# A change to a kernel

A Trainium2 kernel in raw Bass. Each change is traced through the code before it is run; then its result is given, and at the end why.

## The inputs

From the reference program:

~~~python
kernel_name = 'mk_decoder_preln_d1_seqx_r2_945b1c'
~~~

The reference program's inputs, by name, type and shape:

~~~text
x: float32 [4, 1024, 512]
ctx_1024: float32 [4, 64, 512]
mask_Bx1xSxS2_ik1: int32 [4, 1, 1024, 64]
L0_attn_W_qkv: float32 [512, 1536]
L0_attn_W_out: float32 [512, 512]
L0_attn_b_out: float32 [512]
L0_xattn_Wq: float32 [512, 512]
L0_xattn_bq: float32 [512]
L0_xattn_Wk: float32 [512, 512]
L0_xattn_bk: float32 [512]
L0_xattn_Wv: float32 [512, 512]
L0_xattn_bv: float32 [512]
L0_xattn_Wo: float32 [512, 512]
L0_ffn_w1: float32 [512, 2048]
L0_ffn_b1: float32 [2048]
L0_ffn_w2: float32 [2048, 512]
L0_ffn_b2: float32 [512]
~~~

## The kernel

This version passes the check below. Parts that the changes do not touch are left out, as marked.

~~~python
import concourse.bass as bass
from concourse import mybir
from contextlib import ExitStack
P = 128
BATCH, SEQ, E = 4, 1024, 512
EC = E // P
TILE = 512
NB = TILE // P
TILES = BATCH * SEQ // TILE
TILES_PER_BATCH = SEQ // TILE
KEYS = 64
HEADS, HEAD_DIM = 16, 32
PAIRS = HEADS // 2
HEADS_PER_CHUNK = P // HEAD_DIM
FF = 2048
FC = FF // P
LN_EPS = 1e-5
DEN_EPS = 1e-6
SELF_SCALE = float(E) ** -0.5
CROSS_SCALE = float(HEAD_DIM) ** -0.5
MASKED = -3.0e38
STAGES = 3
VALUE_BANK = (1, 2, 3, 4)
SCORE_BANK = (0, 1, 2, 3, 5, 6, 7, 0)
OUT_BANK = (3, 4, 5, 1)
BLOCK_BANK = (6, 7, 0, 2)
PROJ_BANK = (3, 4, 5, 1)
FIRST_BANK = (4, 5, 6, 7)
LN3_BANK = (7, 5, 6, 4)
def decoder_layer_program(nc, x, ctxT, mask, wqkvT, woutT, b_out, xwqT, bq, xwkT, bk, xwvT, bv, xwoT,
                          w1, b1, w2, b2, out):
    fp32, fp32r, i32 = mybir.dt.float32, mybir.dt.float32r, mybir.dt.int32
    ALU, ACT, AX = mybir.AluOpType, mybir.ActivationFunctionType, mybir.AxisListType
    def product(pe, out_ap, lhs, rhs, start, stop):
        pe.matmul(out_ap, lhs[1], rhs[0], start=start, stop=False)
        pe.matmul(out_ap, lhs[0], rhs[1], start=False, stop=False)
        return pe.matmul(out_ap, lhs[0], rhs[0], start=False, stop=stop)
    def f(ap):
        return ap.bitcast(fp32)
    def cols(n, width=P):
        return slice(n * width, (n + 1) * width)
    x_blocks = x.rearrange("b (n p) e -> (b n) p e", p=P)
    out_blocks = out.rearrange("b (n p) e -> (b n) p e", p=P)
    x2_dram = nc.dram_tensor("x2_dram", (TILES * NB, P, E), fp32).ap()
    keys_dram = nc.dram_tensor("keys_dram", (BATCH, P, EC * KEYS), fp32).ap()
    values_dram = nc.dram_tensor("values_dram", (BATCH, P, E), fp32).ap()
    whole = ExitStack()
    with whole:
        def names(stack):
            def sb(name, shape, dt=fp32):
                return stack.enter_context(nc.sbuf_tensor(name, shape, dt))
            def pair(name, shape):
                return sb(name + "_hi", shape, fp32r), sb(name + "_lo", shape, fp32r)
            def sem(name):
                return stack.enter_context(nc.semaphore(name))
            return sb, pair, sem
        def at(hl, *index):
            return tuple(part[(slice(None),) + index] for part in hl)
        sb, pair, sem = names(whole)
        bank = [whole.enter_context(nc.psum_tensor(f"bank{i}", [P, TILE], fp32)) for i in range(8)]
        ident = sb("ident", [P, P])
        resid = sb("resid", [P, 2, NB, E])
        zn = sb("zn", [P, NB, E])
        zT = pair("zT", [P, EC, TILE])
        w1_raw = sb("w1_raw", [P, STAGES, EC, P])
        w2_raw = sb("w2_raw", [P, STAGES, E])
        stats = sb("stats", [P, NB, 6])
        mv1, mv2, mv3 = sb("mv1", [P, NB, 2]), sb("mv2", [P, NB, 2]), sb("mv3", [P, NB, 2])
        ve1, ve2, ve3 = sb("ve1", [P, NB]), sb("ve2", [P, NB]), sb("ve3", [P, NB])
        rstd1, rstd2, rstd3 = sb("rstd1", [P, NB]), sb("rstd2", [P, NB]), sb("rstd3", [P, NB])
        minus_half = sb("minus_half", [P, NB])
        x_loaded = [sem(f"x_loaded{i}") for i in range(NB)]
        x2_stored = [sem(f"x2_stored{i}") for i in range(NB)]
        x2_loaded = [sem(f"x2_loaded{i}") for i in range(NB)]
        w1_loaded = [sem(f"w1_loaded{i}") for i in range(STAGES)]
        w2_loaded = [sem(f"w2_loaded{i}") for i in range(STAGES)]
        ln1, ln2, ln3 = (tuple(sem(f"{n}_{what}") for what in ("stats", "mv", "ve", "rstd", "ready"))
                         for n in ("ln1", "ln2", "ln3"))
        z1_ready, z2_ready, z3_ready = ln1[4], ln2[4], ln3[4]
        z1T_done, z1T_hi, z1T_lo = sem("z1T_done"), sem("z1T_hi"), sem("z1T_lo")
        z2T_done, z2T_hi, z2T_lo = sem("z2T_done"), sem("z2T_hi"), sem("z2T_lo")
        z3T_done, z3T_hi, z3T_lo = sem("z3T_done"), sem("z3T_hi"), sem("z3T_lo")
        filled = sem("filled")
        def chunks(ap):
            return ap.rearrange("p (c t) -> p c t", c=EC)
        def norm_stats(dve, rows_of, mv, ln, t):
            for i in range(NB):
                dve.bn_stats(stats[:, i, :], rows_of(i)).then_inc(ln[0], 1)
            dve.wait_ge(ln[0], NB * (t + 1))
            dve.nop(nofuse=True)
            for i in range(NB):
                dve.bn_aggr(mv[:, i, :], stats[:, i, :]).then_inc(ln[1], 1)
        def norm_rstd(pool, mv, ve, rstd, ln, t):
            pool.wait_ge(ln[1], NB * (t + 1))
            pool.nop(nofuse=True)
            pool.tensor_scalar(ve[:, :], mv[:, :, 1], LN_EPS, None, ALU.add).then_inc(ln[2], 1)
            pool.wait_ge(ln[2], t + 1)
            pool.tensor_tensor(rstd[:, :], ve[:, :], minus_half[:, :], ALU.pow).then_inc(ln[3], 1)
        def norm_rows(dve, rows_of, mv, rstd, ln, t):
            dve.wait_ge(ln[3], t + 1)
            for i in range(NB):
                dve.tensor_scalar(zn[:, i, :], rows_of(i), mv[:, i, 0:1], rstd[:, i:i + 1],
                                  ALU.subtract, ALU.mult).then_inc(ln[4], 1)
        def transposed_rows(pe, ready, t, i, to_bank, done):
            pe.wait_ge(ready, NB * t + i + 1)
            for c in range(EC):
                last = pe.transpose(bank[to_bank][:, cols(c)], zn[:, i, cols(c)], ident[:, :])
            last.then_inc(done, 1)
        def transpose_high(act, i, from_bank, done, made, t):
            act.wait_ge(done, NB * t + i + 1)
            act.activation(zT[0][:, :, cols(i)], chunks(bank[from_bank][:, :]), ACT.Copy).then_inc(made, 1)
        def transpose_low(dve, i, from_bank, hi_made, made, t):
            dve.wait_ge(hi_made, NB * t + i + 1)
            dve.tensor_tensor(zT[1][:, :, cols(i)], chunks(bank[from_bank][:, :]), f(zT[0][:, :, cols(i)]),
                              ALU.subtract).then_inc(made, 1)
        def load_ff_weights(sp, c):
            s = c % STAGES
            sp.dma_start(w1_raw[:, s, :, :], w1[:, cols(c)].rearrange("(c p) n -> p c n", p=P)
                         ).then_inc(w1_loaded[s], 16)
            sp.dma_start(w2_raw[:, s, :], w2[cols(c), :]).then_inc(w2_loaded[s], 16)
        def load_x2(sp, t, slot, i):
            sp.dma_start(resid[:, slot, i, :], x2_dram[t * NB + i, :, :]).then_inc(x2_loaded[i], 16)
        layer = ExitStack()
        with layer:
            sb, pair, sem = names(layer)
            wqk = pair("wqk", [P, EC, E])
            wvo = pair("wvo", [P, EC, E])
            wq = pair("wq", [P, EC, E])
            wo = pair("wo", [P, EC, E])
            x_in = sb("x_in", [P, NB, E])
            bq_col = sb("bq_col", [P, EC])
            bout_row = sb("bout_row", [P, E])
            causal = sb("causal", [P, P])
            kb = pair("kb", [P, EC, P])
            vb = pair("vb", [P, PAIRS, P])
            kv_stored = sem("kv_stored")
            def load_x(sp, t, i):
                sp.dma_start(x_in[:, i, :], x_blocks[t * NB + i, :, :]).then_inc(x_loaded[i], 16)
            setup = ExitStack()
            with setup:
                sb, pair, sem = names(setup)
                RAWS, PARTS = 2 * NB, 8
                part = pair("part", [P, PARTS, E])
                ctx_raw = sb("ctx_raw", [P, EC, BATCH, KEYS])
                ctx2 = pair("ctx2", [P, EC, BATCH, 2, KEYS])
                keysT = sb("keysT", [P, BATCH, EC, KEYS])
                values = sb("values", [P, BATCH, E])
# ... lines 148 to 158 left out
                def raw(n):
                    return resid[:, n % RAWS // NB, n % NB, :]
                CHUNKS = [wqkvT[h * E + c * P:h * E + (c + 1) * P, :] for c in range(EC) for h in (0, 1)]
                for c in range(EC):
                    CHUNKS += [wqkvT[2 * E + c * P:2 * E + (c + 1) * P, :], woutT[cols(c), :]]
                CHUNKS += [w[cols(c), :] for w in (xwkT, xwvT, xwqT, xwoT) for c in range(EC)]
                FOLDED = 24
                TARGET = [at(part, n % PARTS) for n in range(FOLDED)]
                TARGET += [at(w, c) for w in (wq, wo) for c in range(EC)]
                with nc.Block() as block:
                    @block.sync
# ... lines 170 to 191 left out
                        def split_high(n):
                            act.wait_ge(raw_loaded[n % RAWS], 16 * (n // RAWS + 1))
                            if PARTS <= n < FOLDED:
                                act.wait_ge(part_used, (n - PARTS) // 2 + 1)
                            act.activation(TARGET[n][0], raw(n), ACT.Copy).then_inc(split_hi, 1)
                        def evacuate_high(hl, banks, done, made):
                            act.wait_ge(done, 1)
                            for m in range(EC):
                                act.activation(hl[0][:, m, :], bank[banks + m][:, :], ACT.Copy).then_inc(made, 1)
# ... lines 201 to 223 left out
                    def _(dve):
                        def split_low(n):
                            dve.wait_ge(split_hi, n + 1)
                            dve.tensor_tensor(TARGET[n][1], raw(n), f(TARGET[n][0]), ALU.subtract
                                              ).then_inc(split_lo, 1)
                        def evacuate_low(hl, banks, hi, made):
                            for m in range(EC):
                                dve.wait_ge(hi, m + 1)
                                dve.tensor_tensor(hl[1][:, m, :], bank[banks + m][:, :], f(hl[0][:, m, :]),
                                                  ALU.subtract).then_inc(made, 1)
# ... lines 234 to 251 left out
                        for b in range(BATCH):
                            dve.tensor_tensor(values[:, b, :], bank[4 + b][:, :], bv_row[:, :], ALU.add
                                              ).then_inc(values_out, 1)
                        for i in range(NB):
                            transpose_low(dve, i, i, z1T_hi, z1T_lo, 0)
                    @block.gpsimd
                    def _(pool):
                        pool.memset(ident[:, :], 0.0).then_inc(filled, 1)
                        pool.memset(causal[:, :], 0.0).then_inc(filled, 1)
                        pool.memset(minus_half[:, :], -0.5).then_inc(filled, 1)
                        for part_ in (*kb, *vb):
                            pool.memset(f(part_[:, :, :]), 0.0).then_inc(filled, 1)
                        pool.wait_ge(filled, 7)
                        pool.affine_select(out=ident[:, :], in_=ident[:, :], compare_op=ALU.not_equal, fill=1.0,
                                           base=0, pattern=[[-1, P]], channel_multiplier=1).then_inc(shaped, 1)
                        pool.affine_select(out=causal[:, :], in_=causal[:, :], compare_op=ALU.is_ge, fill=MASKED,
                                           base=0, pattern=[[-1, P]], channel_multiplier=1).then_inc(shaped, 1)
                        norm_rstd(pool, mv1, ve1, rstd1, ln1, 0)
# ... lines 270 to 276 left out
                    def _(pe):
                        def fold(first_chunk, banks, done):
                            for c in range(EC):
                                n = first_chunk + 2 * c
                                pe.wait_ge(split_lo, n + 2)
                                for m in range(EC):
                                    last = product(pe, bank[banks + m][:, :], at(part, n % PARTS, cols(m)),
                                                   at(part, (n + 1) % PARTS), c == 0, c == EC - 1)
                                last.then_inc(part_used if c < EC - 1 else done, 1)
                                if c == EC - 1:
                                    pe.wait_ge(done, 1)
# ... lines 288 to 292 left out
                        for c in range(EC):
                            pe.wait_ge(split_lo, 16 + c + 1)
                            for m in range(EC):
                                last = product(pe, bank[m][:, 0:BATCH * KEYS], at(part, (16 + c) % PARTS, cols(m)),
                                               at(ctx2, c, slice(None), 0), c == 0, c == EC - 1)
                        last.then_inc(keys_done, 1)
                        pe.wait_ge(wvo_lo, EC)
                        for c in range(EC):
                            pe.wait_ge(split_lo, 20 + c + 1)
                            for b in range(BATCH):
                                last = product(pe, bank[4 + b][:, :], at(ctx2, c, b), at(part, (20 + c) % PARTS),
                                               c == 0, c == EC - 1)
                        last.then_inc(values_done, 1)
                        pe.wait_ge(shaped, 2)
                        pe.wait_ge(keys_out, EC)
                        for i in range(NB):
                            transposed_rows(pe, z1_ready, 0, i, i, z1T_done)
            both = ExitStack()
            with both:
                sb, pair, sem = names(both)
                yv = pair("yv", [P, EC, TILE])
                qo = pair("qo", [P, EC, TILE])
                attn = pair("attn", [P, 4, TILE])
                act_in = sb("act_in", [P, 3, TILE])
                mask_i = sb("mask_i", [P, TILE], i32)
                mask_f = sb("mask_f", [P, TILE])
                keys_now = sb("keys_now", [P, EC, KEYS])
                values_now = sb("values_now", [P, E])
                prob = sb("prob", [P, NB, P])
                probT = pair("probT", [P, TILE])
                nmax, nbias = sb("nmax", [P, NB]), sb("nbias", [P, NB])
                sums, den, rden = sb("sums", [P, NB]), sb("den", [P, NB]), sb("rden", [P, NB])
                mask_loaded, mask_ready = sem("mask_loaded"), sem("mask_ready")
                y_done, s1_done, v_done, pT_done, pv_done = (
                    sem("y_done"), sem("s1_done"), sem("v_done"), sem("pT_done"), sem("pv_done"))
                q_done, s2_done, o_done, proj_done = sem("q_done"), sem("s2_done"), sem("o_done"), sem("proj_done")
                y_hi, v_hi, pT_hi, q_hi, o_hi = sem("y_hi"), sem("v_hi"), sem("pT_hi"), sem("q_hi"), sem("o_hi")
                y_lo, v_lo, pT_lo, q_lo, o_lo = sem("y_lo"), sem("v_lo"), sem("pT_lo"), sem("q_lo"), sem("o_lo")
                s1_masked, s1_max, s1_bias, s1_exp, s1_den, s1_rden, prob_ready = (
                    sem("s1_masked"), sem("s1_max"), sem("s1_bias"), sem("s1_exp"), sem("s1_den"),
                    sem("s1_rden"), sem("prob_ready"))
                s2_masked, attn_full, attn_lo = sem("s2_masked"), sem("attn_full"), sem("attn_lo")
                kv_loaded, kv_hi, kv_ready = sem("kv_loaded"), sem("kv_hi"), sem("kv_ready")
                x_biased, x1_ready, x2_ready = sem("x_biased"), sem("x1_ready"), sem("x2_ready")
                BLOCKS = []
                for h in range(HEADS_PER_CHUNK):
                    r = cols(h, HEAD_DIM)
                    BLOCKS.append((tuple(k[r, :, cols(h % 2, KEYS)] for k in kb), keys_now[r, :, :]))
                for h in range(HEADS_PER_CHUNK):
                    r = cols(h % 2, KEYS)
                    BLOCKS.append((
                        tuple(v[r, :, :].rearrange("p (m o) n -> p m o n", o=2)[:, :, h // 2, cols(h, HEAD_DIM)]
                              for v in vb),
                        values_now[r, :].rearrange("p (m h e) -> p m h e", m=EC, e=HEAD_DIM)[:, :, h, :]))
                def pipeline(engine, step):
                    step(0, None, 0)
                    step(1, 0, 1)
                    with engine.Fori(0, (TILES - 2) // 2) as n:
                        for u in range(2):
                            step(2 * n + u + 2, 2 * n + u + 1, u)
                    step(None, TILES - 1, 0)
                def first(t):
                    return isinstance(t, int) and t == 0
                with nc.Block() as block:
                    @block.sync
                    def _(sp):
                        def load_mask(t):
                            for d in range(2):
                                sp.dma_start(mask_i[d * KEYS:(d + 1) * KEYS, :], mask[t, :, :]
                                             ).then_inc(mask_loaded, 16)
                        def load_kv(t):
                            batch = t // TILES_PER_BATCH
                            sp.dma_start(keys_now[:, :, :].rearrange("p c k -> p (c k)"), keys_dram[batch, :, :]
                                         ).then_inc(kv_loaded, 16)
                            sp.dma_start(values_now[:, :], values_dram[batch, :, :]).then_inc(kv_loaded, 16)
                        sp.wait_ge(kv_stored, 32)
                        load_kv(0)
                        load_mask(0)
                        with sp.Fori(0, TILES - 1) as t:
                            for i in range(NB):
                                sp.wait_ge(x1_ready, NB * t + i + 1)
                                load_x(sp, t + 1, i)
                            sp.wait_ge(kv_ready, len(BLOCKS) * (t + 1))
                            load_kv(t + 1)
                            sp.wait_ge(mask_ready, t + 1)
                            load_mask(t + 1)
                        for i in range(NB):
                            sp.wait_ge(x1_ready, NB * (TILES - 1) + i + 1)
                            sp.dma_start(x_in[:, i, :], x2_dram[i, :, :]).then_inc(x_loaded[i], 16)
                        for c in range(STAGES):
                            load_ff_weights(sp, c)
                    @block.gpsimd
                    def _(pool):
                        def silu_low(b, j):
                            pool.wait_ge(attn_full, PAIRS * b + j + 1)
                            pool.tensor_tensor(attn[1][:, j % 4, :], act_in[:, j % 3, :], f(attn[0][:, j % 4, :]),
                                               ALU.subtract).then_inc(attn_lo, 1)
                        def step(a, b, par):
                            if a is not None and not first(a):
                                norm_rstd(pool, mv1, ve1, rstd1, ln1, a)
                            if a is None:
                                norm_rstd(pool, mv3, ve3, rstd3, ln3, 0)
                            if b is not None:
                                for j in range(4):
                                    silu_low(b, j)
                            if a is not None:
                                pool.wait_ge(z1_ready, NB * (a + 1))
                                for i in range(NB):
                                    pool.tensor_tensor(x_in[:, i, :], x_in[:, i, :], bout_row[:, :], ALU.add
                                                       ).then_inc(x_biased, 1)
                            if b is not None:
                                for j in range(4, 8):
                                    silu_low(b, j)
                            if a is not None:
                                norm_rstd(pool, mv2, ve2, rstd2, ln2, a)
                        pipeline(pool, step)
                    @block.scalar
                    def _(act):
                        def y_high(a, m):
                            act.wait_ge(y_done, EC * a + m + 1)
                            act.activation(yv[0][:, m, :], bank[4 + m][:, :], ACT.Copy).then_inc(y_hi, 1)
                        def v_high(a, i):
                            act.wait_ge(v_done, NB * a + i + 1)
                            act.activation(yv[0][:, i, :], bank[VALUE_BANK[i]][:, :], ACT.Copy).then_inc(v_hi, 1)
                        def o_high(b, m):
                            act.wait_ge(o_done, EC * b + m + 1)
                            act.activation(qo[0][:, m, :], bank[OUT_BANK[m]][:, :], ACT.Copy).then_inc(o_hi, 1)
# ... lines 420 to 424 left out
                        def step(a, b, par):
                            if b is not None:
                                act.wait_ge(kv_loaded, 32 * (b + 1))
                                for (hi, _), source in BLOCKS:
                                    act.activation(hi, source, ACT.Copy).then_inc(kv_hi, 1)
                                for m in range(EC):
                                    act.wait_ge(q_done, EC * b + m + 1)
                                    act.activation(qo[0][:, m, :], bank[m][:, :], ACT.Identity,
                                                   bias=bq_col[:, m:m + 1]).then_inc(q_hi, 1)
                            if a is not None and not first(a):
                                for i in range(NB):
                                    transpose_high(act, i, 4 + i, z1T_done, z1T_hi, a)
                            if b is not None:
                                for j in range(4):
                                    silu(b, j)
                            if a is not None:
                                for m in range(EC):
                                    y_high(a, m)
                                act.wait_ge(s1_bias, a + 1)
                                for i in range(NB):
                                    act.activation(prob[:, i, :], prob[:, i, :], ACT.Exp, bias=nbias[:, i:i + 1],
                                                   scale=SELF_SCALE, accum_out=sums[:, i:i + 1]
                                                   ).then_inc(s1_exp, 1)
                                v_high(a, 0)
                                v_high(a, 1)
                            if b is not None:
                                if a is None:
                                    for i in range(NB):
                                        transpose_high(act, i, FIRST_BANK[i], z3T_done, z3T_hi, 0)
                                o_high(b, 0)
                                o_high(b, 1)
                                silu(b, 4)
                                silu(b, 5)
                            if a is not None:
                                act.wait_ge(pT_done, a + 1)
                                act.activation(probT[0][:, :], bank[1][:, :], ACT.Copy).then_inc(pT_hi, 1)
                            if b is not None:
                                silu(b, 6)
                                silu(b, 7)
                            if a is not None:
                                v_high(a, 2)
                                v_high(a, 3)
                            if b is not None:
                                o_high(b, 2)
                                o_high(b, 3)
                            if a is not None:
                                for i in range(NB):
                                    transpose_high(act, i, BLOCK_BANK[i], z2T_done, z2T_hi, a)
                            if b is not None:
                                for i in range(NB):
                                    act.wait_ge(x2_ready, NB * b + i + 1)
                                    act.dma_start(x2_dram[b * NB + i, :, :], resid[:, 1 - par, i, :]
                                                  ).then_inc(x2_stored[i], 16)
# ... lines 478 to 480 left out
                    def _(dve):
                        def low(hl, m, from_bank, hi_made, made, value):
                            dve.wait_ge(hi_made, value)
                            dve.tensor_tensor(hl[1][:, m, :], bank[from_bank][:, :], f(hl[0][:, m, :]),
                                              ALU.subtract).then_inc(made, 1)
                        def v_low(a, i):
                            low(yv, i, VALUE_BANK[i], v_hi, v_lo, NB * a + i + 1)
                        def o_low(b, m):
                            low(qo, m, OUT_BANK[m], o_hi, o_lo, EC * b + m + 1)
                        def q_low(b, m):
                            dve.wait_ge(q_hi, EC * b + m + 1)
                            dve.scalar_tensor_tensor(qo[1][:, m, :], bank[m][:, :], bq_col[:, m:m + 1],
                                                     f(qo[0][:, m, :]), ALU.add, ALU.subtract).then_inc(q_lo, 1)
                        def mask_scores(b, j):
                            dve.wait_ge(s2_done, PAIRS * b + j + 1)
# ... lines 496 to 499 left out
                        def x1_rows(i, par):
                            return resid[:, par, i, :]
                        def step(a, b, par):
                            if a is not None and not first(a):
                                for i in range(NB):
                                    dve.wait_ge(x_loaded[i], 16 * (a + 1))
                                dve.nop(nofuse=True)
                                norm_stats(dve, lambda i: x_in[:, i, :], mv1, ln1, a)
                            if a is None:
                                for i in range(NB):
                                    dve.wait_ge(x_loaded[i], 16 * (TILES + 1))
                                norm_stats(dve, lambda i: x_in[:, i, :], mv3, ln3, 0)
                            if b is not None:
                                dve.wait_ge(mask_loaded, 32 * (b + 1))
                                dve.tensor_scalar(mask_f[:, :], mask_i[:, :], 0.0, None, ALU.not_equal
                                                  ).then_inc(mask_ready, 1)
                                dve.wait_ge(kv_hi, len(BLOCKS) * (b + 1))
                                for (hi, lo), source in BLOCKS:
                                    dve.tensor_tensor(lo, source, f(hi), ALU.subtract).then_inc(kv_ready, 1)
                                q_low(b, 0)
                                q_low(b, 1)
                            if a is not None and not first(a):
                                dve.wait_ge(z2T_done, NB * a)
                                norm_rows(dve, lambda i: x_in[:, i, :], mv1, rstd1, ln1, a)
                            if a is None:
                                dve.wait_ge(z2T_done, NB * TILES)
                                norm_rows(dve, lambda i: x_in[:, i, :], mv3, rstd3, ln3, 0)
                            if b is not None:
                                q_low(b, 2)
                                q_low(b, 3)
                            if a is not None and not first(a):
                                for i in range(NB):
                                    transpose_low(dve, i, 4 + i, z1T_hi, z1T_lo, a)
                            if b is not None:
                                dve.wait_ge(mask_ready, b + 1)
                                for j in range(4):
                                    mask_scores(b, j)
                            if a is not None:
                                for m in range(EC):
                                    low(yv, m, 4 + m, y_hi, y_lo, EC * a + m + 1)
                                dve.wait_ge(s1_done, a + 1)
                                for i in range(NB):
                                    dve.tensor_tensor(prob[:, i, :], bank[0][:, cols(i)], causal[:, :], ALU.add
                                                      ).then_inc(s1_masked, 1)
                                dve.wait_ge(s1_masked, NB * (a + 1))
                                dve.reduce_max(nmax[:, :], prob[:, :, :], AX.X, negate=True).then_inc(s1_max, 1)
                                dve.wait_ge(s1_max, a + 1)
                                dve.tensor_scalar(nbias[:, :], nmax[:, :], SELF_SCALE, None, ALU.mult
                                                  ).then_inc(s1_bias, 1)
                                v_low(a, 0)
                                v_low(a, 1)
                                dve.wait_ge(s1_exp, NB * (a + 1))
                                dve.tensor_scalar(den[:, :], sums[:, :], DEN_EPS, None, ALU.add).then_inc(s1_den, 1)
                                dve.wait_ge(s1_den, a + 1)
                                dve.reciprocal(rden[:, :], den[:, :]).then_inc(s1_rden, 1)
                                dve.wait_ge(s1_rden, a + 1)
                                for i in range(NB):
                                    dve.tensor_scalar(prob[:, i, :], prob[:, i, :], rden[:, i:i + 1], None, ALU.mult
                                                      ).then_inc(prob_ready, 1)
                            else:
                                for i in range(NB):
                                    transpose_low(dve, i, FIRST_BANK[i], z3T_hi, z3T_lo, 0)
                            if b is not None:
                                o_low(b, 0)
                                o_low(b, 1)
                                for j in range(4, 7):
                                    mask_scores(b, j)
                            if a is not None:
                                dve.wait_ge(pT_hi, a + 1)
                                dve.tensor_tensor(probT[1][:, :], bank[1][:, :], f(probT[0][:, :]), ALU.subtract
                                                  ).then_inc(pT_lo, 1)
                            if b is not None:
                                mask_scores(b, 7)
                            if a is not None:
                                v_low(a, 2)
                                v_low(a, 3)
                                dve.wait_ge(x_biased, NB * (a + 1))
                                for i in range(NB):
# ... lines 578 to 580 left out
                                    dve.tensor_tensor(x1_rows(i, par), bank[BLOCK_BANK[i]][:, :], x_in[:, i, :],
                                                      ALU.add).then_inc(x1_ready, 1)
                                dve.wait_ge(x1_ready, NB * (a + 1))
                                dve.nop(nofuse=True)
# ... lines 585 to 596 left out
                            def second_residual(i):
                                dve.wait_ge(proj_done, NB * b + i + 1)
                                dve.tensor_tensor(resid[:, 1 - par, i, :], bank[PROJ_BANK[i]][:, :],
                                                  resid[:, 1 - par, i, :], ALU.add).then_inc(x2_ready, 1)
                            if b is not None:
                                for i in range(3):
# ... lines 603 to 611 left out
                    def _(pe):
                        def project(to_bank, lhs, rhs, done):
                            for c in range(EC):
                                last = product(pe, bank[to_bank][:, :], lhs(c), rhs(c), c == 0, c == EC - 1)
                            last.then_inc(done, 1)
                        def value_rows(i):
                            project(VALUE_BANK[i], lambda c: at(zT, c, cols(i)), lambda c: at(wvo, c), v_done)
                        def cross_scores(m):
                            rows = [cols(n, 2 * HEAD_DIM) for n in range(2)]
                            for hl_k, hl_q in ((1, 0), (0, 1), (0, 0)):
                                for n, r in enumerate(rows):
                                    last = pe.matmul(bank[SCORE_BANK[2 * m + n]][:, :], kb[hl_k][r, m, :],
                                                     qo[hl_q][r, m, :], start=(hl_k, hl_q) == (1, 0),
                                                     stop=(hl_k, hl_q) == (0, 0))
                                    if (hl_k, hl_q) == (0, 0):
                                        last.then_inc(s2_done, 1)
                        def cross_output(b, m):
                            pe.wait_ge(attn_lo, PAIRS * b + 2 * m + 2)
                            for n in range(2):
                                j = 2 * m + n
                                last = product(pe, bank[OUT_BANK[m]][:, :], at(vb, j), at(attn, j % 4),
                                               n == 0, n == 1)
                            last.then_inc(o_done, 1)
                        def output_rows(b, i):
                            for c in range(EC):
                                if i == 0 and c > 0:
                                    pe.wait_ge(o_lo, EC * b + c + 1)
                                last = product(pe, bank[PROJ_BANK[i]][:, :], at(qo, c, cols(i)), at(wo, c),
                                               c == 0, c == EC - 1)
                            last.then_inc(proj_done, 1)
                        def step(a, b, par):
                            if b is not None:
                                pe.wait_ge(z2T_lo, NB * (b + 1))
                                for m in range(EC):
                                    if m == 1 and not first(b):
                                        pe.wait_ge(x2_ready, NB * b)
                                    project(m, lambda c: at(wq, c, cols(m)), lambda c: at(zT, c), q_done)
                            if a is not None and not first(a):
                                for i in range(NB):
                                    transposed_rows(pe, z1_ready, a, i, 4 + i, z1T_done)
                            if b is not None:
                                pe.wait_ge(kv_ready, len(BLOCKS) * (b + 1))
                                for m in range(2):
                                    pe.wait_ge(q_lo, EC * b + 2 * m + 2)
                                    cross_scores(m)
                            if a is not None:
                                pe.wait_ge(z1T_lo, NB * (a + 1))
                                for m in range(EC):
                                    project(4 + m, lambda c: at(wqk, c, cols(m)), lambda c: at(zT, c), y_done)
                                if b is not None:
                                    pe.wait_ge(s2_masked, PAIRS * b + 4)
                                value_rows(0)
                                pe.wait_ge(y_lo, EC * (a + 1))
                                for i in range(NB):
                                    for c in range(EC):
                                        last = product(pe, bank[0][:, cols(i)], at(yv, c, cols(i)),
                                                       at(zT, c, cols(i)), c == 0, c == EC - 1)
                                last.then_inc(s1_done, 1)
                                value_rows(1)
                            else:
                                for i in range(NB):
                                    transposed_rows(pe, z3_ready, 0, i, FIRST_BANK[i], z3T_done)
                                pe.wait_ge(s2_masked, PAIRS * b + 4)
                            if b is not None:
                                if a is None:
                                    pe.wait_ge(z3T_lo, NB)
                                cross_output(b, 0)
                                cross_output(b, 1)
                                if a is not None:
                                    pe.wait_ge(s1_masked, NB * (a + 1))
                                cross_scores(2)
                                cross_scores(3)
                            if a is not None:
                                pe.wait_ge(prob_ready, NB * (a + 1))
                                pe.wait_ge(v_lo, NB * a + 2)
                                for i in range(NB):
                                    last = pe.transpose(bank[1][:, cols(i)], prob[:, i, :], ident[:, :])
                                last.then_inc(pT_done, 1)
                                if b is not None:
                                    pe.wait_ge(o_lo, EC * b + 2)
                                value_rows(2)
                                value_rows(3)
                                pe.wait_ge(pT_lo, a + 1)
                                if b is not None:
                                    pe.wait_ge(s2_masked, PAIRS * (b + 1))
                                for i in range(NB):
                                    if i >= 2:
                                        pe.wait_ge(v_lo, NB * a + i + 1)
                                    product(pe, bank[BLOCK_BANK[i]][:, :], at(probT, cols(i)), at(yv, i), True, True
                                            ).then_inc(pv_done, 1)
                            if b is not None:
                                cross_output(b, 2)
                                cross_output(b, 3)
                                for i in range(3):
                                    output_rows(b, i)
                            if a is not None:
                                for i in range(NB):
                                    transposed_rows(pe, z2_ready, a, i, BLOCK_BANK[i], z2T_done)
                            if b is not None:
                                output_rows(b, 3)
                        pipeline(pe, step)
        feed = ExitStack()
        with feed:
            sb, pair, sem = names(feed)
            w1p = pair("w1p", [P, EC, FF])
            w2p = pair("w2p", [P, FC, E])
            b1_col = sb("b1_col", [P, FC])
            b2_row = sb("b2_row", [P, E])
            hid = pair("hid", [P, 4, TILE])
            gelu_out = sb("gelu_out", [P, 2, TILE])
            out_stored = [sem(f"out_stored{i}") for i in range(NB)]
            b_loaded, x2_biased = sem("b_loaded"), sem("x2_biased")
            w1_hi, w1_lo, w2_hi, w2_lo = sem("w1_hi"), sem("w1_lo"), sem("w2_hi"), sem("w2_lo")
            up_done, hid_full, hid_lo, out_ready = sem("up_done"), sem("hid_full"), sem("hid_lo"), sem("out_ready")
            down_done, rows_done = sem("down_done"), sem("rows_done")
            DOWNS = FC - 1
            def feed_tiles(engine, step):
                step(0, True, 0)
                with engine.Fori(0, (TILES - 2) // 2) as n:
                    for u in range(2):
                        step(2 * n + u + 1, True, 1 - u)
                step(TILES - 1, False, 1)
            def splits_weights(t):
                return isinstance(t, int) and t == 0
            with nc.Block() as block:
                @block.sync
                def _(sp):
                    def step(t, more, par):
                        if splits_weights(t):
                            sp.dma_start(b1_col[:, :], b1).then_inc(b_loaded, 16)
                            sp.dma_start(b2_row[:, :], b2.partition_broadcast(P)).then_inc(b_loaded, 16)
                            for i in range(NB):
                                sp.wait_ge(x2_stored[i], 16 * TILES)
                                load_x2(sp, 0, 0, i)
                            for c in range(STAGES, FC):
                                sp.wait_ge(w1_lo, c - STAGES + 1)
                                sp.wait_ge(w2_lo, c - STAGES + 1)
                                load_ff_weights(sp, c)
                                if c == 6:
                                    sp.wait_ge(x2_biased, NB)
                                    for i in range(NB):
                                        load_x2(sp, 1, 1, i)
                        elif more:
                            for i in range(NB):
                                sp.wait_ge(out_stored[i], 16 * t)
                                load_x2(sp, t + 1, 1 - par, i)
                        for i in range(NB):
                            sp.wait_ge(out_ready, NB * t + i + 1)
                            sp.dma_start(out_blocks[t * NB + i, :, :], resid[:, par, i, :]
                                         ).then_inc(out_stored[i], 16)
# ... lines 762 to 765 left out
                def _(pool):
                    def add_bias(t, slot):
# ... lines 768 to 771 left out
                        for i in range(NB):
                            pool.tensor_tensor(resid[:, slot, i, :], resid[:, slot, i, :], b2_row[:, :], ALU.add
                                               ).then_inc(x2_biased, 1)
                    def split_w2(c):
# ... lines 776 to 781 left out
                    def step(t, more, par):
                        if splits_weights(t):
                            for c in range(FC):
                                split_w2(c)
                                if c == 3:
                                    add_bias(0, 0)
                        if more:
                            norm_rstd(pool, mv3, ve3, rstd3, ln3, t + 1)
                            add_bias(t + 1, 1 - par)
# ... lines 791 to 793 left out
                def _(act):
                    def split_w1(c):
                        act.wait_ge(w1_loaded[c % STAGES], 16 * (c // STAGES + 1))
                        act.activation(w1p[0][:, :, cols(c)], w1_raw[:, c % STAGES, :, :], ACT.Copy
                                       ).then_inc(w1_hi, 1)
                    def step(t, more, par):
                        for c in range(FC):
                            if splits_weights(t) and c + 2 < FC:
                                split_w1(c + 2)
                            act.wait_ge(up_done, FC * t + c + 1)
                            if c >= 4:
                                act.wait_ge(down_done, DOWNS * t + c - 3)
                            act.activation(hid[0][:, c % 4, :], bank[4 + c % 3][:, :], ACT.Gelu,
                                           bias=b1_col[:, c:c + 1])
                            if c >= 2:
                                act.wait_ge(hid_lo, FC * t + c - 1)
                            act.activation(gelu_out[:, c % 2, :], bank[4 + c % 3][:, :], ACT.Gelu,
                                           bias=b1_col[:, c:c + 1]).then_inc(hid_full, 1)
                        if more:
                            for i in range(NB):
                                transpose_high(act, i, LN3_BANK[i], z3T_done, z3T_hi, t + 1)
# ... lines 815 to 819 left out
                def _(dve):
                    def split_w1(c):
                        dve.wait_ge(w1_hi, c + 1)
                        dve.tensor_tensor(w1p[1][:, :, cols(c)], w1_raw[:, c % STAGES, :, :],
                                          f(w1p[0][:, :, cols(c)]), ALU.subtract).then_inc(w1_lo, 1)
                    def step(t, more, par):
                        for c in range(FC):
                            if splits_weights(t) and c + 2 < FC:
                                split_w1(c + 2)
                            if c == 8 and more:
                                for i in range(NB):
                                    dve.wait_ge(x2_loaded[i], 16 * (t + 2))
                                dve.nop(nofuse=True)
                                norm_stats(dve, lambda i: resid[:, 1 - par, i, :], mv3, ln3, t + 1)
                            if c == 12 and more:
                                dve.wait_ge(z3T_done, NB * (t + 1))
                                norm_rows(dve, lambda i: resid[:, 1 - par, i, :], mv3, rstd3, ln3, t + 1)
                            dve.wait_ge(hid_full, FC * t + c + 1)
                            dve.tensor_tensor(hid[1][:, c % 4, :], gelu_out[:, c % 2, :], f(hid[0][:, c % 4, :]),
                                              ALU.subtract).then_inc(hid_lo, 1)
                        if more:
                            for i in range(NB):
                                transpose_low(dve, i, LN3_BANK[i], z3T_hi, z3T_lo, t + 1)
                        dve.wait_ge(x2_biased, NB * (t + 1))
                        for i in range(NB):
                            dve.wait_ge(rows_done, NB * t + i + 1)
                            dve.tensor_tensor(resid[:, par, i, :], bank[i][:, :], resid[:, par, i, :], ALU.add
                                              ).then_inc(out_ready, 1)
                    split_w1(0)
# ... lines 849 to 851 left out
                def _(pe):
                    def up(t, c):
# ... lines 854 to 857 left out
                        for k in range(EC):
                            last = product(pe, bank[4 + c % 3][:, :], at(w1p, k, cols(c)), at(zT, k),
                                           k == 0, k == EC - 1)
                        last.then_inc(up_done, 1)
                    def down(t, c):
                        if splits_weights(t):
# ... lines 864 to 867 left out
                        for i in range(NB):
                            last = product(pe, bank[i][:, :], at(hid, c % 4, cols(i)), at(w2p, c),
                                           c == 0, c == FC - 1)
                            if c == FC - 1:
                                last.then_inc(rows_done, 1)
                        if c < FC - 1:
                            last.then_inc(down_done, 1)
                    def next_rows(t, i):
                        transposed_rows(pe, z3_ready, t + 1, i, LN3_BANK[i], z3T_done)
                    def step(t, more, par):
                        pe.wait_ge(z3T_lo, NB * (t + 1))
                        for c in range(FC):
                            up(t, c)
                            if c >= 2:
                                down(t, c - 2)
                        if more:
                            next_rows(t, 0)
                            pe.wait_ge(hid_full, FC * t + FC - 2)
                            next_rows(t, 1)
                            pe.wait_ge(hid_full, FC * t + FC - 1)
                            next_rows(t, 2)
                        down(t, FC - 2)
                        if more:
                            pe.wait_ge(hid_full, FC * (t + 1))
                            next_rows(t, 3)
                        down(t, FC - 1)
                    feed_tiles(pe, step)
def kernel(x, ctx_1024, mask_Bx1xSxS2_ik1, L0_attn_W_qkv, L0_attn_W_out, L0_attn_b_out, L0_xattn_Wq, L0_xattn_bq,
# ... lines 896 to 900 left out
    def columns(v):
        return np.asarray(v).reshape(-1, P).T
    mask_tiles = np.asarray(mask_Bx1xSxS2_ik1).reshape(TILES, TILE, KEYS).transpose(0, 2, 1)
    laid_out = {
        "x": x, "ctxT": np.asarray(ctx_1024).transpose(2, 0, 1), "mask": mask_tiles,
# ... lines 906 to 910 left out
    }
    nc = bacc.Bacc("TRN2", target_bir_lowering=False, num_devices=1)
    arrays, args = {}, []
    for name, value in laid_out.items():
        a = np.ascontiguousarray(value)
        arrays[f"in_{name}"] = a
        args.append(nc.dram_tensor(f"in_{name}", a.shape, mybir.dt.from_np(a.dtype), kind="ExternalInput").ap())
    args.append(nc.dram_tensor("out_dram", (BATCH, SEQ, E), mybir.dt.float32, kind="ExternalOutput").ap())
    decoder_layer_program(nc, *args)
    result = run_bass_kernel_spmd(nc, [arrays], core_ids=[0])
    return result.results[0]["out_dram"]
~~~

## The check

Each version is built for the chip and then run in the instruction-level simulator with its race detector on. The run must end, and the outputs must be finite and agree with the reference within bounds. A version can fail by a data race, a semaphore race, a deadlock, NaN or inf, wrong values, a read of memory that it has not written, or a refusal by the build. The simulator fills memory that was never written with NaN and refuses most reads of bytes that still belong to an earlier tile.

## Change 1, to the kernel above

~~~diff
--- before.py
+++ after.py
@@ -21,6 +21,7 @@
 MASKED = -3.0e38
 STAGES = 3
 VALUE_BANK = (1, 2, 3, 4)
+SELF_BANK = (0, 7)
 SCORE_BANK = (0, 1, 2, 3, 5, 6, 7, 0)
 OUT_BANK = (3, 4, 5, 1)
 BLOCK_BANK = (6, 7, 0, 2)
@@ -61,7 +62,8 @@
         ident = sb("ident", [P, P])
         resid = sb("resid", [P, 2, NB, E])
         zn = sb("zn", [P, NB, E])
-        zT = pair("zT", [P, EC, TILE])
+        zT_parts = sb("zT", [P, 2, EC, TILE], fp32r)
+        zT = zT_parts[:, 0, :, :], zT_parts[:, 1, :, :]
         w1_raw = sb("w1_raw", [P, STAGES, EC, P])
         w2_raw = sb("w2_raw", [P, STAGES, E])
         stats = sb("stats", [P, NB, 6])
@@ -328,8 +330,8 @@
                 q_done, s2_done, o_done, proj_done = sem("q_done"), sem("s2_done"), sem("o_done"), sem("proj_done")
                 y_hi, v_hi, pT_hi, q_hi, o_hi = sem("y_hi"), sem("v_hi"), sem("pT_hi"), sem("q_hi"), sem("o_hi")
                 y_lo, v_lo, pT_lo, q_lo, o_lo = sem("y_lo"), sem("v_lo"), sem("pT_lo"), sem("q_lo"), sem("o_lo")
-                s1_masked, s1_max, s1_bias, s1_exp, s1_den, s1_rden, prob_ready = (
-                    sem("s1_masked"), sem("s1_max"), sem("s1_bias"), sem("s1_exp"), sem("s1_den"),
+                s1_large, s1_masked, s1_max, s1_bias, s1_exp, s1_den, s1_rden, prob_ready = (
+                    sem("s1_large"), sem("s1_masked"), sem("s1_max"), sem("s1_bias"), sem("s1_exp"), sem("s1_den"),
                     sem("s1_rden"), sem("prob_ready"))
                 s2_masked, attn_full, attn_lo = sem("s2_masked"), sem("attn_full"), sem("attn_lo")
                 kv_loaded, kv_hi, kv_ready = sem("kv_loaded"), sem("kv_hi"), sem("kv_ready")
@@ -344,6 +346,9 @@
                         tuple(v[r, :, :].rearrange("p (m o) n -> p m o n", o=2)[:, :, h // 2, cols(h, HEAD_DIM)]
                               for v in vb),
                         values_now[r, :].rearrange("p (m h e) -> p m h e", m=EC, e=HEAD_DIM)[:, :, h, :]))
+                def self_scores(i, part_):
+                    return bank[SELF_BANK[i // 2]][:, :].rearrange(
+                        "p (i s n) -> p i s n", i=2, s=2)[:, i % 2, part_, :]
                 def pipeline(engine, step):
                     step(0, None, 0)
                     step(1, 0, 1)
@@ -537,9 +542,13 @@
                             if a is not None:
                                 for m in range(EC):
                                     low(yv, m, 4 + m, y_hi, y_lo, EC * a + m + 1)
-                                dve.wait_ge(s1_done, a + 1)
-                                for i in range(NB):
-                                    dve.tensor_tensor(prob[:, i, :], bank[0][:, cols(i)], causal[:, :], ALU.add
+                                for i in range(NB):
+                                    dve.wait_ge(s1_done, NB * a + i + 1)
+                                    dve.tensor_tensor(prob[:, i, :], self_scores(i, 0), causal[:, :], ALU.add
+                                                      ).then_inc(s1_large, 1)
+                                for i in range(NB):
+                                    dve.wait_ge(s1_large, NB * a + i + 1)
+                                    dve.tensor_tensor(prob[:, i, :], self_scores(i, 1), prob[:, i, :], ALU.add
                                                       ).then_inc(s1_masked, 1)
                                 dve.wait_ge(s1_masked, NB * (a + 1))
                                 dve.reduce_max(nmax[:, :], prob[:, :, :], AX.X, negate=True).then_inc(s1_max, 1)
@@ -664,9 +673,11 @@
                                 pe.wait_ge(y_lo, EC * (a + 1))
                                 for i in range(NB):
                                     for c in range(EC):
-                                        last = product(pe, bank[0][:, cols(i)], at(yv, c, cols(i)),
-                                                       at(zT, c, cols(i)), c == 0, c == EC - 1)
-                                last.then_inc(s1_done, 1)
+                                        pe.matmul(self_scores(i, slice(None)), yv[0][:, c, cols(i)],
+                                                  zT_parts[:, :, c, cols(i)], start=c == 0, stop=False)
+                                        last = pe.matmul(self_scores(i, 1), yv[1][:, c, cols(i)],
+                                                         zT[0][:, c, cols(i)], start=False, stop=c == EC - 1)
+                                    last.then_inc(s1_done, 1)
                                 value_rows(1)
                             else:
                                 for i in range(NB):
@@ -677,10 +688,13 @@
                                     pe.wait_ge(z3T_lo, NB)
                                 cross_output(b, 0)
                                 cross_output(b, 1)
+                                cross_scores(2)
                                 if a is not None:
                                     pe.wait_ge(s1_masked, NB * (a + 1))
-                                cross_scores(2)
                                 cross_scores(3)
+                            if b is None:
+                                value_rows(2)
+                                value_rows(3)
                             if a is not None:
                                 pe.wait_ge(prob_ready, NB * (a + 1))
                                 pe.wait_ge(v_lo, NB * a + 2)
@@ -689,8 +703,8 @@
                                 last.then_inc(pT_done, 1)
                                 if b is not None:
                                     pe.wait_ge(o_lo, EC * b + 2)
-                                value_rows(2)
-                                value_rows(3)
+                                    value_rows(2)
+                                    value_rows(3)
                                 pe.wait_ge(pT_lo, a + 1)
                                 if b is not None:
                                     pe.wait_ge(s2_masked, PAIRS * (b + 1))
~~~

### Trace

1. Hunks in order.
- `SELF_BANK = (0, 7)`: self scores now use PSUM banks 0 and 7.
- `zT` becomes one fp32r SBUF tensor `[P, 2, EC, TILE]`, and `zT` is a pair of views of it.
- New semaphore `s1_large`.
- `self_scores(i, part_)` returns a view of bank 0 for i = 0, 1 and of bank 7 for i = 2, 3.
- DVE: the per-block wait is `s1_done >= NB * a + i + 1`. Part 0 plus `causal` goes to `prob` (increments `s1_large`), then part 1 plus `prob` goes to `prob` (increments `s1_masked`).
- PE: two matmuls per c, the first 256 columns wide, and `s1_done` is incremented once per i.
- PE: `cross_scores(2)` moves ahead of the `s1_masked` wait. For b None, `value_rows(2)` and `value_rows(3)` move ahead of the `prob_ready` wait.
- PE: the old calls of `value_rows(2)` and `value_rows(3)` now stand under `b is not None`.

2. The `zT` views. `zT[0]` is `zT_parts[:, 0, :, :]`, shape [128, 4, 512]. `at(zT, c, cols(i))` gives [128, 128], and `f(zT[0][:, :, cols(i)])` gives [128, 4, 128], as before. The total size is unchanged: 2 × 4 × 512 × 4 = 16384 bytes per partition. Writers are still `transpose_high` on part 0 and `transpose_low` on part 1. The PE reads both after `pe.wait_ge(z1T_lo, NB * (a + 1))`, and that count implies the high parts too, since DVE waits on `hi_made`. This closes.

3. Shapes of the new matmul. `"p (i s n) -> p i s n"` with i = 2, s = 2 over 512 columns gives n = 128. For i = 0 the output is bank 0 columns 0–255, for i = 1 bank 0 columns 256–511, for i = 2 bank 7 columns 0–255, and for i = 3 bank 7 columns 256–511. The moving operand `zT_parts[:, :, c, cols(i)]` is [128, 2, 128], which is 256 columns. The output is one contiguous 1024-byte run within one bank, and partitions come from dim 0. Both operands are fp32r, as elsewhere. This is legal by the PSUM rules for matmul outputs.

4. Is the sum still right? At c = 0 the wide matmul has `start=True` and writes hi·hi to part 0 and hi·lo to part 1. Then `yv[1]` times `zT[0]` adds lo·hi to part 1. For c = 1..3 both accumulate. The three terms match `product`. Does the start of i = 1 damage i = 0? It clears the written-bits of the whole bank 0, not the data, and group 0 has no later matmul. The same holds for i = 3 against i = 2 in bank 7. Part 0 never receives `stop=True`, but the Trainium skill's page on PSUM says `last_mm` has no observable effect on hardware. The values are right if the reads are ordered.

5. Who owned bank 7 before the scores? `project(4 + m, ...)` with m = 3 wrote it, and ACT and DVE read it. `pe.wait_ge(y_lo, EC * (a + 1))` follows the DVE read, which itself follows `y_hi`. For bank 0, when b exists, `pe.wait_ge(s2_masked, PAIRS * b + 4)` precedes. In step 0 bank 0 held the z1T transpose, closed by the `z1T_lo` wait. Entry to both banks is closed.

6. Exit from banks 0 and 7. `cross_scores(3)` uses `SCORE_BANK[6]` = 7 and `SCORE_BANK[7]` = 0, and stands after `pe.wait_ge(s1_masked, NB * (a + 1))`. `BLOCK_BANK` uses 7 and 0 later, after `pT_lo`, which depends on `s1_masked` through `prob_ready`. Both close.

7. The moved `cross_scores(2)` writes banks 5 and 6. Their last contents are the y products, drained by the `y_lo` wait, or for a None the z3 transposes, drained by `pe.wait_ge(z3T_lo, NB)`. Its `qo` chunk m = 2 needs `q_lo` >= 4b + 3, and the earlier loop waited for 4b + 4. `s2_done` still rises in the order j = 4, 5, 6, 7. No wait of DVE stands in front of a value the PE now gives later, so no cycle forms. Part of `mask_scores` and all of `silu` are left out.

8. The moved `value_rows(2)` and `value_rows(3)` in step 0 write banks 3 and 4. Bank 3 held a z1T block, and bank 4 a y product; both are drained by waits already passed. Could `v_high(a, 2)` overwrite `yv` while self scores still read it? ACT must first pass `s1_bias`, which follows all four `s1_masked` increments and thus all four `s1_done`. This closes.

9. DVE's second loop. `dve.wait_ge(s1_large, NB * a + i + 1)` orders each read of `prob[:, i, :]` after its write on the same engine. Each instruction has one PSUM input. Earlier PE reads of `prob` for tile a - 1 ended before that tile's `pT_hi`, which DVE waited for. `s1_large` adds one semaphore, and the printed declarations total under the 256 on the core, of which some are reserved.

10. Now the bank while the first scores are read. In step a = 0 the PE issues eight matmuls for i = 0 into bank 0 and the last sets `s1_done` = 1. Without any wait it issues eight matmuls for i = 1, into bank 0 columns 256–511. DVE finished the `low(yv, ...)` instructions that the PE needed for `y_lo`, so it already stands at `dve.wait_ge(s1_done, NB * a + i + 1)`, satisfied by 1. It then reads `self_scores(0, 0)`, bank 0 columns 0–127, all 128 partitions. Does anything order this read against the PE's matmuls of i = 1? The next value, `s1_done` = 2, is waited on only for the next read, and the PE waits on nothing of DVE inside the loop. The columns are disjoint, but the bank and all four quadrants are the same. The Trainium skill's page on PSUM says a TensorE write and a VectorE read in one bank × quadrant collide even at disjoint columns, and asks for semaphore guards by bank.

11. Other trips. `s1_done` = 3 lets DVE read bank 7 columns 0–127 while the PE writes i = 3 into bank 7 columns 256–511: the same fault. In the middle tiles, for example a = 4, `s1_done` = 17 releases the read of bank 0 while i = 1 is running. The last tile a = 7 repeats it at 29 and 31. The former code incremented `s1_done` only after every matmul of bank 0, so it held the bank apart. The part 1 reads come after all of the first loop, whose last wait is `s1_done` = NB * a + 4, so they are safe from these writes.

12. Weighing. Data, shapes, exit waits and the moved calls close. The fault left is the read of bank 0 at `s1_done` = 1 against the unordered matmuls for i = 1, and it is repeated in bank 7. It arises in step 0, with DVE idle at the wait, so overlap is expected on practically every schedule. The forecast is a PSUM bank conflict reported as a data race, before any value is compared.

Verdict before the run: it fails with a data race (chance of passing: 9 in 100).

### Result

The version failed with a data race.

~~~text
PsumBankConflict: PSUM bank conflict (core 0): DVE READ(bank0) and the earlier PE WRITE(bank0) both use PSUM bank 0, partitions 0-31, and nothing orders them: the earlier instruction is PE instruction #284 and engine DVE is only synchronized with PE instructions through #276.
Prior Instruction I-2267 :  PE Matmult out=[dt.float32@bank0_set+384:[[512, 128], [1, 128]]] in=[dt.float32r@zT_set+1664:[[4096, 128], [1, 128]], dt.float32r@yv_lo_set+1664:[[2048, 128], [1, 128]]] start_tensor_calc=False stop_tensor_calc=True tile_size=(128, 128) tile_position=(0, 0)  update:S[s1_done]++1
Current Instruction I-1423 : DVE TensorTensor wait:S[s1_done]>=1 out=[dt.float32@prob_set:[[512, 128], [1, 128]]] in=[dt.float32@bank0_set:[[512, 128], [1, 128]], dt.float32@causal_set:[[128, 128], [1, 128]]] op=AluOpType.add  update:S[s1_large]++1
~~~

## Trying a fix

Step 10 found it: PE #284 is the last `i = 1` matmul (bank0+384), eight after #276, which DVE's `s1_done` >= 1 covers. The wait must cover both blocks of a bank; the rounded count also mends step 11's bank 7 case without stalling the PE.

~~~diff
--- before.py
+++ after.py
@@ -544,5 +544,5 @@
                                     low(yv, m, 4 + m, y_hi, y_lo, EC * a + m + 1)
                                 for i in range(NB):
-                                    dve.wait_ge(s1_done, NB * a + i + 1)
+                                    dve.wait_ge(s1_done, NB * a + 2 * (i // 2) + 2)
                                     dve.tensor_tensor(prob[:, i, :], self_scores(i, 0), causal[:, :], ALU.add
                                                       ).then_inc(s1_large, 1)
~~~

The counts become 4a + 2, 4a + 2, 4a + 4 and 4a + 4, so bank 0 is read after both its blocks and bank 7 after both of its own. The PE reaches 4a + 4 without needing a DVE read inside the loop, so no cycle arises, and no storage is added. The remaining risk is a second fault hidden by this early stop, in the moved calls or the unstopped part 0 group; their traced order makes that unlikely. Chance of passing: 88 in 100.

The patched version passed the check.

The patched version passed the check, so reading each bank only after both of its blocks cures the reported conflict; it was not run on a chip. The `zT_parts` matmuls and the moved calls stay. What goes is DVE's read of a bank's first block during its second block's matmuls, which was the fault; DVE may still read bank 0 while PE fills bank 7. Incrementing `s1_done` once per bank in the PE loop would also do, with matching counts.

## Why change 1 failed

The deciding rule, from the message and the Trainium skill's page on PSUM, is that accesses by two engines to one bank and quadrant must be ordered, even at disjoint columns. The first kernel also read bank 0 block by block, but incremented `s1_done` only after all its matmuls. By that page a chip raises `PSUM_COLLISION` (status 1004) and colliding reads mostly return wrong data when the accesses overlap. This kernel was not run on a chip.

The trace in hindsight. The forecast was right, and step 10 decided it. Step 11's values recount correctly: 3 for bank 7 in tile 0, 17 in tile 4, 29 and 31 in tile 7. The message names bank 0 alone, so the bank 7 conflict rests on the code and was not shown by a run. The patched version keeps the `zT_parts` views, the wide matmul, the unstopped part 0 and the moved `cross_scores(2)` and `value_rows` calls, and it passed, which settles those doubts for the simulator only. Step 7 rested partly on left-out lines of `mask_scores` and `silu`.

To carry over. When one completion increment is split into one per block, check whether the next block's matmuls still write the PSUM bank and quadrants that the released read uses, whatever their columns. Each such write must be ordered before the read, for example by the count that releases it, or after the read, for example by a wait of the PE on it.
